# A change to a kernel

A Trainium2 kernel in Tile for eight cores. Each change is traced through the code before it is run; then its result is given, and at the end why.

## The inputs

From the reference program:

~~~python
kernel_name = 'mk_flamingo_gated_d1_seqx_r4_51d8a4'
~~~

The reference program's inputs, by name, type and shape, before any split over the cores:

~~~text
x: bfloat16 [16, 256, 256]
ctx_1024: bfloat16 [16, 256, 256]
g_xattn: bfloat16 [1]
g_ffn: bfloat16 [1]
L0_xattn_Wq: bfloat16 [256, 256]
L0_xattn_bq: bfloat16 [256]
L0_xattn_Wk: bfloat16 [256, 256]
L0_xattn_bk: bfloat16 [256]
L0_xattn_Wv: bfloat16 [256, 256]
L0_xattn_bv: bfloat16 [256]
L0_ffn_router_kernel_DE: bfloat16 [256, 8]
L0_ffn_kernel_gating_EDF: bfloat16 [8, 256, 512]
L0_ffn_kernel_up_EDF: bfloat16 [8, 256, 512]
L0_ffn_kernel_down_EFD: bfloat16 [8, 512, 256]
~~~

## The kernel

This version passes the check below. Lines that stand in the diff are not repeated here, as marked.

~~~python
import concourse.bass as bass
import concourse.tile as tile
from concourse import mybir
F32 = mybir.dt.float32
BF16 = mybir.dt.bfloat16
AF = mybir.ActivationFunctionType
OP = mybir.AluOpType
AX = mybir.AxisListType
PSUM = bass.MemoryType.PSUM
P = 128
D = 256
H = 16
HD = 16
E = 8
F = 512
C = 128
EPS = 1e-5
def input_shard_spec():
    ax = ("core_a", "core_b", "hbm")
    return {"x": (ax, None, None), "ctx_1024": (ax, None, None)}
def kernel(tc, ins, outs):
    nc = tc.nc
    x, ctx = ins["x"], ins["ctx_1024"]
    out = outs[0]
    from contextlib import ExitStack
    I32 = mybir.dt.int32
    U32 = mybir.dt.uint32
    F16 = mybir.dt.float16
    ET = mybir.EngineType
    with ExitStack() as st:
        const = st.enter_context(tc.tile_pool(name="const", bufs=1))
        wpool = st.enter_context(tc.tile_pool(name="wpool", bufs=1))
        act = st.enter_context(tc.tile_pool(name="act", bufs=1))
        work = st.enter_context(tc.tile_pool(name="work", bufs=2))
        ps_s = st.enter_context(tc.tile_pool(name="ps_s", bufs=2, space=PSUM))
        ps_o = st.enter_context(tc.tile_pool(name="ps_o", bufs=1, space=PSUM))
        ps_m = st.enter_context(tc.tile_pool(name="ps_m", bufs=2, space=PSUM))
        def ctile(pool, shape, dt, name):
            return pool.tile(shape, dt, name=name, tag=name)
        def wtile(shape, dt, name, bufs=2):
            return work.tile(shape, dt, name=name, tag=name, bufs=bufs)
        def psum_m(shape, dt):
            return ps_m.tile(shape, dt, name="pm", tag="m")
        def psum_s(shape, dt=F32):
            return ps_s.tile(shape, dt, name="sc", tag="sc")
        def psum_o(shape=(P, 2, 512)):
            return ps_o.tile(list(shape), F32, name="po", tag="po")
        xt = ctile(act, [P, 2, 2, D], BF16, "xt")
        ct = ctile(act, [P, 2, 2, D], BF16, "ct")
        brow = ctile(const, [2, H, 32], BF16, "brow")
        gt = ctile(const, [P, 2], BF16, "gt")
# ... lines 52 to 77 stand in the diff
            u_ = ctile(wpool, [P, 2, F], BF16, f"wu{e}")
            d_ = ctile(wpool, [P, 4, D], BF16, f"wd{e}")
            nc.sync.dma_start(out=g_[:], in_=ins["L0_ffn_kernel_gating_EDF"][e].rearrange("(k p) f -> p k f", p=P))
            nc.sync.dma_start(out=u_[:], in_=ins["L0_ffn_kernel_up_EDF"][e].rearrange("(k p) f -> p k f", p=P))
            nc.sync.dma_start(out=d_[:], in_=ins["L0_ffn_kernel_down_EFD"][e].rearrange("(k p) d -> p k d", p=P))
# ... lines 83 to 128 stand in the diff
                ev(out=dst[:, :, :, 0:HD], in_=pt[:].rearrange("p k (h i) -> p k h i", h=H))
        def xpose(src, b, dst, ev):
# ... lines 131 to 385 stand in the diff
            cc.remote_dma_broadcast_einops(every[:], mine[:].rearrange("p b j d -> p (b j d)"), remote_sem=recv,
                                           repeat="R p f -> S p R f")
            cc.wait_inc(recv, 16, acquire=[every[:]])
        ov = out.rearrange("(r b) (p j) d -> b p r (j d)", b=2, j=2)
        for b in range(2):
            nc.sync.dma_start(out=ov[b], in_=every[:].rearrange("p r (b f) -> b p r f", b=2)[b])
~~~

## The check

Each version is built for the chip and then run in the instruction-level simulator with its race detector on. The run must end, and the outputs must be finite and agree with the reference within bounds. A version can fail by a data race, a semaphore race, a deadlock, NaN or inf, wrong values, a read of memory that it has not written, or a refusal by the build. The simulator fills memory that was never written with NaN and refuses most reads of bytes that still belong to an earlier tile. Tile gives a tile its slot at its first write; tiles of one tag take their slots in the order in which the code first writes them, while other ready work may be reordered; a deadlock over slots is found when the kernel is built.

## Change 1, to the kernel above

~~~diff
--- before.py
+++ after.py
@@ -52,26 +52,64 @@
         bvb = ctile(const, [P, D], BF16, "bvb")
         wr = ctile(const, [P, 2, E], BF16, "wr")
         w_in = {n: ctile(wpool, [P, 2, D], BF16, "raw" + n) for n in ("Wk", "Wq", "Wv")}
-        nc.vector.memset(brow[:], 0.0)
-        def ldw(n):
-            nc.scalar.dma_start(out=w_in[n][:], in_=ins["L0_xattn_" + n].rearrange("(k p) d -> p k d", p=P))
+        wqp = ctile(wpool, [P, 2, H, 32], BF16, "wqp")
+        wkp = ctile(wpool, [P, 2, H, 32], BF16, "wkp")
+        wvT = ctile(wpool, [P, 2, D], BF16, "wvT")
+        ident = ctile(const, [P, P], BF16, "ident")
+        mhalf = ctile(const, [P, 2], F32, "mhalf")
+        va = ctile(act, [P, 2, 2, H, HD + 1], BF16, "va")
+        tg = ctile(const, [P, 2], F32, "tg")
+        dume = ctile(const, [P, 1], F32, "dume")
+        warm = ctile(const, [P, 512], BF16, "warm")
+        bqk = ctile(const, [P, 4, 2], F32, "bqk")
+        cT = ctile(act, [P, 2, 4, P], BF16, "cT")
+        xnT = ctile(act, [P, 2, 4, P], BF16, "xnT")
+        qT = ctile(act, [P, 2, 4, 2 * P], BF16, "qT")
+        kT = ctile(act, [P, 2, 4, 2 * P], BF16, "kT")
+        x1 = ctile(act, [P, 2, 2, D], F32, "x1")
+        mine = ctile(act, [P, 2, 2, D], BF16, "mine")
+        xb = ctile(act, [P, 2, 2, D], F32, "xb")
+        tbv = ctile(const, [P, D], F32, "tbv")
+        identf = ctile(const, [P, P], F32, "identf")
+        onesf = ctile(const, [P, P], F32, "onesf")
+        tri = ctile(const, [P, P], BF16, "tri")
+        ones = ctile(const, [P, P], BF16, "ones")
+        iotac = ctile(const, [P, C], BF16, "iotac")
+        iota8 = ctile(const, [P, E], F32, "iota8")
+        wrc = ctile(const, [P, 2, E], F32, "wrc")
+        wrf = ctile(const, [P, 2, E], F32, "wrf")
+        V, A, T, G = nc.vector, nc.scalar, nc.tensor, nc.gpsimd
+        MS = tc.manual_schedule(engines={ET.PE, ET.Activation, ET.DVE, ET.Pool, ET.SP})
+        MS.__enter__()
+        def ldw(eng, n):
+            eng.dma_start(out=w_in[n][:], in_=ins["L0_xattn_" + n].rearrange("(k p) d -> p k d", p=P))
         def ldx(b):
             nc.sync.dma_start(out=xt[:, b], in_=x[b].rearrange("(p j) d -> p j d", j=2))
         def ldc(b):
             nc.sync.dma_start(out=ct[:, b], in_=ctx[b].rearrange("(p j) d -> p j d", j=2))
+        V.memset(warm[:], 1.0)
+        V.memset(brow[:], 0.0)
+        V.memset(wkp[:], 0.0)
+        V.memset(wqp[:], 0.0)
+        V.memset(dume[:], 0.0)
         ldx(0)
-        ldw("Wk")
+        ldw(A, "Wk")
         ldc(0)
-        ldw("Wq")
+        ldw(A, "Wq")
+        G.memset(ident[:], 0.0)
+        G.affine_select(out=ident[:], in_=ident[:], compare_op=OP.not_equal, fill=1.0, base=0,
+                        pattern=[[-1, P]], channel_multiplier=1)
+        G.memset(mhalf[:], -0.5)
         nc.sync.dma_start(out=brow[0:1, :, 0:HD], in_=ins["L0_xattn_bq"].rearrange("(o h i) -> o h i", o=1, h=H))
         nc.sync.dma_start(out=brow[1:2, :, 0:HD], in_=ins["L0_xattn_bk"].rearrange("(o h i) -> o h i", o=1, h=H))
-        ldw("Wv")
+        A.activation(dume[:], dume[:], AF.Exp)
+        ldw(nc.sync, "Wv")
         nc.sync.dma_start(out=gt[:, 0:1], in_=ins["g_xattn"][:].partition_broadcast(P))
         ldx(1)
         ldc(1)
         nc.sync.dma_start(out=bvb[:], in_=ins["L0_xattn_bv"][:].partition_broadcast(P))
+        nc.sync.dma_start(out=wr[:], in_=ins["L0_ffn_router_kernel_DE"].rearrange("(k p) e -> p k e", p=P))
         nc.sync.dma_start(out=gt[:, 1:2], in_=ins["g_ffn"][:].partition_broadcast(P))
-        nc.sync.dma_start(out=wr[:], in_=ins["L0_ffn_router_kernel_DE"].rearrange("(k p) e -> p k e", p=P))
         wg, wu, wd = [], [], []
         for e in range(E):
             g_ = ctile(wpool, [P, 2, F], BF16, f"wg{e}")
@@ -83,46 +121,33 @@
             wg.append(g_)
             wu.append(u_)
             wd.append(d_)
-        wqp = ctile(wpool, [P, 2, H, 32], BF16, "wqp")
-        wkp = ctile(wpool, [P, 2, H, 32], BF16, "wkp")
-        wvT = ctile(wpool, [P, 2, D], BF16, "wvT")
-        nc.vector.memset(wkp[:], 0.0)
-        nc.vector.memset(wqp[:], 0.0)
-        dume = ctile(const, [P, 1], F32, "dume")
-        nc.vector.memset(dume[:], 0.0)
-        nc.scalar.activation(dume[:], dume[:], AF.Exp)
-        ident = ctile(const, [P, P], BF16, "ident")
-        nc.gpsimd.memset(ident[:], 0.0)
-        nc.gpsimd.affine_select(out=ident[:], in_=ident[:], compare_op=OP.not_equal, fill=1.0, base=0,
-                                pattern=[[-1, P]], channel_multiplier=1)
-        mhalf = ctile(const, [P, 2], F32, "mhalf")
-        nc.gpsimd.memset(mhalf[:], -0.5)
-        va = ctile(act, [P, 2, 2, H, HD + 1], BF16, "va")
-        nc.gpsimd.memset(va[:, :, :, :, HD:HD + 1], 1.0)
-        tg = ctile(const, [P, 2], F32, "tg")
-        def layernorm(srcs, tagp):
+        def vcopy(out, in_):
+            V.tensor_copy(out=out, in_=in_)
+        def acopy(out, in_):
+            A.copy(out=out, in_=in_)
+        def ln_stats(srcs, tagp):
             n = len(srcs)
             mv = wtile([P, n, 2], F32, "mv" + tagp)
             bs = wtile([P, n, 6], F32, "bs" + tagp)
             for i, s in enumerate(srcs):
-                nc.vector.bn_stats(out=bs[:, i], in_=s)
-                nc.vector.bn_aggr(out=mv[:, i, :], in_=bs[:, i])
+                V.bn_stats(out=bs[:, i], in_=s)
+            for i, s in enumerate(srcs):
+                V.bn_aggr(out=mv[:, i, :], in_=bs[:, i])
             ve = wtile([P, n], F32, "ve" + tagp)
-            nc.vector.tensor_scalar(out=ve[:], in0=mv[:, :, 1], scalar1=EPS, scalar2=None, op0=OP.add)
+            V.tensor_scalar(out=ve[:], in0=mv[:, :, 1], scalar1=EPS, scalar2=None, op0=OP.add)
             rs = wtile([P, n], F32, "rs" + tagp)
-            nc.gpsimd.tensor_tensor(out=rs[:], in0=ve[:], in1=mhalf[:, 0:n], op=OP.pow)
+            G.tensor_tensor(out=rs[:], in0=ve[:], in1=mhalf[:, 0:n], op=OP.pow)
             return mv, rs
-        bqk = ctile(const, [P, 4, 2], F32, "bqk")
-        cT = ctile(act, [P, 2, 4, P], BF16, "cT")
-        xnT = ctile(act, [P, 2, 4, P], BF16, "xnT")
-        qT = ctile(act, [P, 2, 4, 2 * P], BF16, "qT")
-        kT = ctile(act, [P, 2, 4, 2 * P], BF16, "kT")
+        def ln_apply(dst, srcs, mv, rs):
+            for j, s in enumerate(srcs):
+                V.tensor_scalar(out=dst[:, j], in0=s, scalar1=mv[:, j, 0:1], scalar2=rs[:, j:j + 1],
+                                op0=OP.subtract, op1=OP.mult)
         def w_transposes(n, dst, ev):
             pt = psum_m([P, 2, D], BF16)
             for dk in range(2):
                 for ek in range(2):
-                    nc.tensor.transpose(out=pt[:, dk, ek * P:(ek + 1) * P],
-                                        in_=w_in[n][:, ek, dk * P:(dk + 1) * P], identity=ident[:])
+                    T.transpose(out=pt[:, dk, ek * P:(ek + 1) * P], in_=w_in[n][:, ek, dk * P:(dk + 1) * P],
+                                identity=ident[:])
             if n == "Wv":
                 ev(out=dst[:], in_=pt[:])
             else:
@@ -131,255 +156,315 @@
             pt = psum_m([P, 2, 2, P], BF16)
             for j in range(2):
                 for dk in range(2):
-                    nc.tensor.transpose(out=pt[:, dk, j], in_=src[:, j, dk * P:(dk + 1) * P], identity=ident[:])
+                    T.transpose(out=pt[:, dk, j], in_=src[:, j, dk * P:(dk + 1) * P], identity=ident[:])
             ev(out=dst[:, :, 2 * b:2 * b + 2], in_=pt[:])
-        def proj(b, dst, wp, src, bi, alloc, ng, engs):
-            for g0 in range(0, 4, ng):
-                pp = alloc([P, ng, 2 * P], F32)
-                for gg in range(ng):
-                    g = g0 + gg
-                    for dk in range(2):
-                        nc.tensor.matmul(pp[:, gg], lhsT=wp[:, dk, 4 * g:4 * g + 4].rearrange("p h i -> p (h i)"),
-                                         rhs=src[:, dk, 2 * b:2 * b + 2].rearrange("p j t -> p (j t)"),
-                                         start=(dk == 0), stop=(dk == 1))
-                for gg in range(ng):
-                    g = g0 + gg
-                    if engs[g] == "v":
-                        nc.vector.tensor_scalar(out=dst[:, b, g], in0=pp[:, gg], scalar1=bqk[:, g, bi:bi + 1],
-                                                scalar2=None, op0=OP.add)
-                    else:
-                        nc.scalar.activation(dst[:, b, g], pp[:, gg], AF.Identity, bias=bqk[:, g, bi:bi + 1])
-        def ln1(b):
-            mv, rs = layernorm([xt[:, b, j] for j in range(2)], "1")
-            xn = wtile([P, 2, D], BF16, "xn")
-            for j in range(2):
-                nc.vector.tensor_scalar(out=xn[:, j], in0=xt[:, b, j], scalar1=mv[:, j, 0:1],
-                                        scalar2=rs[:, j:j + 1], op0=OP.subtract, op1=OP.mult)
-            return xn
+        def proj(b, dst, wp, src, bi, alloc, g0, ng, engs):
+            pp = alloc([P, ng, 2 * P], F32)
+            for gg in range(ng):
+                g = g0 + gg
+                for dk in range(2):
+                    T.matmul(pp[:, gg], lhsT=wp[:, dk, 4 * g:4 * g + 4].rearrange("p h i -> p (h i)"),
+                             rhs=src[:, dk, 2 * b:2 * b + 2].rearrange("p j t -> p (j t)"),
+                             start=(dk == 0), stop=(dk == 1))
+            for gg in range(ng):
+                g = g0 + gg
+                if engs[gg] == "v":
+                    V.tensor_scalar(out=dst[:, b, g], in0=pp[:, gg], scalar1=bqk[:, g, bi:bi + 1],
+                                    scalar2=None, op0=OP.add)
+                else:
+                    A.activation(dst[:, b, g], pp[:, gg], AF.Identity, bias=bqk[:, g, bi:bi + 1])
         def vproj(b):
             pv = psum_m([P, 2, D], F32)
             for j in range(2):
                 for dk in range(2):
-                    nc.tensor.matmul(pv[:, j], lhsT=cT[:, dk, 2 * b + j], rhs=wvT[:, dk],
-                                     start=(dk == 0), stop=(dk == 1))
-            nc.vector.tensor_scalar(out=va[:, b, :, :, 0:HD], in0=pv[:].rearrange("p j (h i) -> p j h i", h=H),
-                                    scalar1=tg[:, 0:1], scalar2=None, op0=OP.mult)
-        vcopy = nc.vector.tensor_copy
-        def acopy(out, in_):
-            nc.scalar.copy(out=out, in_=in_)
-        xn0 = ln1(0)
+                    T.matmul(pv[:, j], lhsT=cT[:, dk, 2 * b + j], rhs=wvT[:, dk], start=(dk == 0), stop=(dk == 1))
+            V.tensor_scalar(out=va[:, b, :, :, 0:HD], in0=pv[:].rearrange("p j (h i) -> p j h i", h=H),
+                            scalar1=tg[:, 0:1], scalar2=None, op0=OP.mult)
+        pwm_ = psum_s([P, 512])
+        for i in range(6):
+            T.matmul(pwm_[:], lhsT=warm[:, 0:P], rhs=warm[:], start=True, stop=True)
+        mv0, rs0 = ln_stats([xt[:, 0, j] for j in range(2)], "1")
         w_transposes("Wk", wkp, acopy)
         xpose(ct[:, 0], 0, cT, acopy)
-        w_transposes("Wq", wqp, vcopy)
+        w_transposes("Wq", wqp, acopy)
         pb = psum_m([P, 4, 2], BF16)
         for g in range(4):
-            nc.tensor.transpose(out=pb[:, g, :], in_=brow[:, 4 * g:4 * g + 4, :].rearrange("o h i -> o (h i)"),
-                                identity=ident[0:2, 0:2])
+            T.transpose(out=pb[:, g, :], in_=brow[:, 4 * g:4 * g + 4, :].rearrange("o h i -> o (h i)"),
+                        identity=ident[0:2, 0:2])
+        xn0 = wtile([P, 2, D], BF16, "xn")
+        ln_apply(xn0, [xt[:, 0, j] for j in range(2)], mv0, rs0)
         vcopy(out=bqk[:], in_=pb[:])
+        proj(0, kT, wkp, cT, 1, psum_s, 0, 4, "aaaa")
         xpose(xn0, 0, xnT, vcopy)
-        proj(0, kT, wkp, cT, 1, psum_s, 4, "svvv")
-        proj(0, qT, wqp, xnT, 0, psum_s, 4, "vsss")
+        proj(0, qT, wqp, xnT, 0, psum_s, 0, 4, "vvvv")
         w_transposes("Wv", wvT, vcopy)
-        nc.scalar.activation(tg[:, 0:1], gt[:, 0:1], AF.Tanh)
-        vproj(0)
-        x1 = ctile(act, [P, 2, 2, D], F32, "x1")
-        mine = ctile(act, [P, 2, 2, D], BF16, "mine")
-        xb = ctile(act, [P, 2, 2, D], F32, "xb")
-        def attention(b):
-            po = psum_o()
-            pov = po[:, :, 0:H * (HD + 1)].rearrange("p j (h i) -> p j h i", h=H)
-            for hp in range(8):
-                g, hh = divmod(hp * 2, 4)
-                sc = psum_s([P, 2, 2, 2 * P])
-                for kt in range(2):
-                    for i in range(2):
-                        r = 32 * (hh + i)
-                        nc.tensor.matmul(sc[:, i, kt], lhsT=kT[r:r + 32, b, g, kt * P:(kt + 1) * P],
-                                         rhs=qT[r:r + 32, b, g, :], start=True, stop=True)
-                pr = wtile([P, 2, 2, 2 * P], BF16, "pr", 3)
-                nc.scalar.activation(pr[:], sc[:], AF.Exp, scale=0.25)
+        G.memset(va[:, :, :, :, HD:HD + 1], 1.0)
+        G.tensor_copy(out=identf[:], in_=ident[:])
+        G.memset(onesf[:], 1.0 / D)
+        G.memset(tri[:], 1.0)
+        G.affine_select(out=tri[:], in_=tri[:], compare_op=OP.is_gt, fill=0.0, base=0,
+                        pattern=[[1, P]], channel_multiplier=-1)
+        G.affine_select(out=tri[:], in_=tri[:], compare_op=OP.not_equal, fill=512.0, base=0,
+                        pattern=[[-1, P]], channel_multiplier=1)
+        G.memset(ones[:], 1.0)
+        G.iota(iotac[:], pattern=[[1, C]], base=0, channel_multiplier=0, allow_small_or_imprecise_dtypes=True)
+        G.iota(iota8[:], pattern=[[1, E]], base=0, channel_multiplier=0, allow_small_or_imprecise_dtypes=True)
+        po = {}
+        def scores(b, hp):
+            g, hh = divmod(hp * 2, 4)
+            sc = psum_s([P, 2, 2, 2 * P])
+            for kt in range(2):
                 for i in range(2):
-                    h = hp * 2 + i
+                    r = 32 * (hh + i)
+                    T.matmul(sc[:, i, kt], lhsT=kT[r:r + 32, b, g, kt * P:(kt + 1) * P],
+                             rhs=qT[r:r + 32, b, g, :], start=True, stop=True)
+            pr = wtile([P, 2, 2, 2 * P], BF16, "pr", 3)
+            A.activation(pr[:], sc[:], AF.Exp, scale=0.25)
+            return pr
+        def av(b, hp, pr):
+            if hp == 0:
+                po[b] = psum_o()
+            pov = po[b][:, :, 0:H * (HD + 1)].rearrange("p j (h i) -> p j h i", h=H)
+            for i in range(2):
+                h = hp * 2 + i
+                for j in range(2):
+                    for kt in range(2):
+                        T.matmul(pov[:, j, h], lhsT=pr[:, i, kt, j * P:(j + 1) * P], rhs=va[:, b, kt, h],
+                                 start=(kt == 0), stop=(kt == 1))
+        def attn_out(b):
+            pov = po[b][:, :, 0:H * (HD + 1)].rearrange("p j (h i) -> p j h i", h=H)
+            rl = wtile([P, 2, H], F32, "rl")
+            V.reciprocal(out=rl[:], in_=pov[:, :, :, HD])
+            at = wtile([P, 2, H, HD], F32, "at")
+            V.tensor_tensor(out=at[:], in0=pov[:, :, :, 0:HD],
+                            in1=rl[:].unsqueeze(3).to_broadcast([P, 2, H, HD]), op=OP.mult)
+            V.tensor_tensor(out=x1[:, b], in0=at[:].rearrange("p j h i -> p j (h i)"), in1=xb[:, b], op=OP.add)
+        def route_steps(b, big):
+            R = {}
+            def s0():
+                ptf = psum_m([P, 2, 2, P], F32)
+                for j in range(2):
+                    for dk in range(2):
+                        T.transpose(out=ptf[:, dk, j], in_=x1[:, b, j, dk * P:(dk + 1) * P], identity=identf[:])
+                x1T = wtile([P, 2, 2, P], F32, "x1T")
+                big(out=x1T[:], in_=ptf[:])
+                R["x1T"] = x1T
+                R["mv"], R["rs"] = ln_stats([x1[:, b, j] for j in range(2)], "2")
+            def s1():
+                pl = psum_m([P, 2, E], F32)
+                for j in range(2):
+                    for dk in range(2):
+                        T.matmul(pl[:, j], lhsT=R["x1T"][:, dk, j], rhs=wrc[:, dk], start=(dk == 0), stop=(dk == 1))
+                lg = wtile([P, 2, E], F32, "lg")
+                vcopy(out=lg[:], in_=pl[:])
+                mx = wtile([P, 2, 8], F32, "mx")
+                ix = wtile([P, 2, 8], U32, "ix")
+                for j in range(2):
+                    V.max(out=mx[:, j], in_=lg[:, j])
+                for j in range(2):
+                    V.max_index(out=ix[:, j], in_max=mx[:, j], in_values=lg[:, j])
+                ixf = wtile([P, 2, 2], F32, "ixf")
+                vcopy(out=ixf[:], in_=ix[:, :, 0:2])
+                E12 = wtile([P, 2, 2, E], F32, "E12")
+                V.tensor_tensor(out=E12[:].rearrange("p j k e -> p (j k) e"),
+                                in0=iota8[:].unsqueeze(1).to_broadcast([P, 4, E]),
+                                in1=ixf[:].rearrange("p j k -> p (j k)").unsqueeze(2).to_broadcast([P, 4, E]),
+                                op=OP.is_equal)
+                m2 = wtile([P, 2, E], BF16, "m2")
+                V.tensor_tensor(out=m2[:], in0=E12[:, :, 0], in1=E12[:, :, 1], op=OP.add)
+                hi = wtile([P, 2, D], BF16, "hi")
+                ln_apply(hi, [x1[:, b, j] for j in range(2)], R["mv"], R["rs"])
+                zz = wtile([P, 2, 8], F32, "zz")
+                G.tensor_tensor(out=zz[:], in0=mx[:], in1=mx[:, :, 0:1].to_broadcast([P, 2, 8]), op=OP.subtract)
+                G.tensor_tensor(out=zz[:], in0=zz[:], in1=R["rs"][:].unsqueeze(2).to_broadcast([P, 2, 8]), op=OP.mult)
+                R.update(m2=m2, E12=E12, hi=hi, zz=zz)
+            def s2():
+                m2 = R["m2"]
+                pp = psum_m([P, 3, E], F32)
+                T.matmul(pp[:, 0], lhsT=tri[:], rhs=m2[:, 0], start=True, stop=True)
+                T.matmul(pp[:, 1], lhsT=ones[:], rhs=m2[:, 0], start=True, stop=False)
+                T.matmul(pp[:, 1], lhsT=tri[:], rhs=m2[:, 1], start=False, stop=True)
+                for j in range(2):
+                    T.matmul(pp[:, 2], lhsT=ones[:], rhs=m2[:, j], start=(j == 0), stop=(j == 1))
+                pos = wtile([P, 3, E], F32, "pos")
+                V.tensor_scalar(out=pos[:], in0=pp[:], scalar1=-512.0, scalar2=None, op0=OP.add)
+                nn = wtile([1, E], I32, "nn")
+                V.tensor_scalar(out=nn[:], in0=pos[0:1, 2], scalar1=512.0, scalar2=None, op0=OP.add)
+                S = wtile([P, 2, E, C], BF16, "S")
+                for e in range(E):
                     for j in range(2):
-                        for kt in range(2):
-                            nc.tensor.matmul(pov[:, j, h], lhsT=pr[:, i, kt, j * P:(j + 1) * P], rhs=va[:, b, kt, h],
-                                             start=(kt == 0), stop=(kt == 1))
-            rl = wtile([P, 2, H], F32, "rl")
-            nc.vector.reciprocal(out=rl[:], in_=pov[:, :, :, HD])
-            at = wtile([P, 2, H, HD], F32, "at")
-            nc.vector.tensor_tensor(out=at[:], in0=pov[:, :, :, 0:HD],
-                                    in1=rl[:].unsqueeze(3).to_broadcast([P, 2, H, HD]), op=OP.mult)
-            nc.vector.tensor_tensor(out=x1[:, b], in0=at[:].rearrange("p j h i -> p j (h i)"), in1=xb[:, b],
-                                    op=OP.add)
-        tbv = ctile(const, [P, D], F32, "tbv")
-        nc.gpsimd.tensor_scalar(out=tbv[:], in0=bvb[:], scalar1=tg[:, 0:1], scalar2=None, op0=OP.mult)
-        for b in range(2):
-            for j in range(2):
-                nc.gpsimd.tensor_tensor(out=xb[:, b, j], in0=xt[:, b, j], in1=tbv[:], op=OP.add)
-        attention(0)
-        xn1 = ln1(1)
-        xpose(ct[:, 1], 1, cT, vcopy)
-        xpose(xn1, 1, xnT, vcopy)
-        proj(1, kT, wkp, cT, 1, psum_m, 2, "vvvv")
-        proj(1, qT, wqp, xnT, 0, psum_m, 2, "vvvv")
-        vproj(1)
-        identf = ctile(const, [P, P], F32, "identf")
-        nc.gpsimd.tensor_copy(out=identf[:], in_=ident[:])
-        onesf = ctile(const, [P, P], F32, "onesf")
-        nc.gpsimd.memset(onesf[:], 1.0 / D)
-        tri = ctile(const, [P, P], BF16, "tri")
-        nc.gpsimd.memset(tri[:], 1.0)
-        nc.gpsimd.affine_select(out=tri[:], in_=tri[:], compare_op=OP.is_gt, fill=0.0, base=0,
-                                pattern=[[1, P]], channel_multiplier=-1)
-        nc.gpsimd.affine_select(out=tri[:], in_=tri[:], compare_op=OP.not_equal, fill=512.0, base=0,
-                                pattern=[[-1, P]], channel_multiplier=1)
-        ones = ctile(const, [P, P], BF16, "ones")
-        nc.gpsimd.memset(ones[:], 1.0)
-        iotac = ctile(const, [P, C], F16, "iotac")
-        nc.gpsimd.iota(iotac[:], pattern=[[1, C]], base=512, channel_multiplier=0,
-                       allow_small_or_imprecise_dtypes=True)
-        iota8 = ctile(const, [P, E], F32, "iota8")
-        nc.gpsimd.iota(iota8[:], pattern=[[1, E]], base=0, channel_multiplier=0,
-                       allow_small_or_imprecise_dtypes=True)
-        wrc = ctile(const, [P, 2, E], F32, "wrc")
-        wrf = ctile(const, [P, 2, E], F32, "wrf")
-        nc.gpsimd.tensor_copy(out=wrf[:], in_=wr[:])
-        pwm = psum_m([P, E], F32)
-        for dk in range(2):
-            nc.tensor.matmul(pwm[:], lhsT=onesf[:], rhs=wrf[:, dk], start=(dk == 0), stop=(dk == 1))
-        nc.vector.tensor_tensor(out=wrc[:], in0=wrf[:], in1=pwm[:].unsqueeze(1).to_broadcast([P, 2, E]),
-                                op=OP.subtract)
-        attention(1)
-        nc.scalar.activation(tg[:, 1:2], gt[:, 1:2], AF.Tanh)
-        def route(b):
-            R = {}
-            ptf = psum_m([P, 2, 2, P], F32)
-            for j in range(2):
-                for dk in range(2):
-                    nc.tensor.transpose(out=ptf[:, dk, j], in_=x1[:, b, j, dk * P:(dk + 1) * P], identity=identf[:])
-            x1T = wtile([P, 2, 2, P], F32, "x1T")
-            vcopy(out=x1T[:], in_=ptf[:])
-            pl = psum_m([P, 2, E], F32)
-            for j in range(2):
-                for dk in range(2):
-                    nc.tensor.matmul(pl[:, j], lhsT=x1T[:, dk, j], rhs=wrc[:, dk], start=(dk == 0), stop=(dk == 1))
-            mv, rs = layernorm([x1[:, b, j] for j in range(2)], "2")
-            lg = wtile([P, 2, E], F32, "lg")
-            vcopy(out=lg[:], in_=pl[:])
-            mx = wtile([P, 2, 8], F32, "mx")
-            ix = wtile([P, 2, 8], U32, "ix")
-            for j in range(2):
-                nc.vector.max(out=mx[:, j], in_=lg[:, j])
-                nc.vector.max_index(out=ix[:, j], in_max=mx[:, j], in_values=lg[:, j])
-            ixf = wtile([P, 2, 2], F32, "ixf")
-            vcopy(out=ixf[:], in_=ix[:, :, 0:2])
-            E12 = wtile([P, 2, 2, E], F32, "E12")
-            nc.vector.tensor_tensor(out=E12[:].rearrange("p j k e -> p (j k) e"),
-                                    in0=iota8[:].unsqueeze(1).to_broadcast([P, 4, E]),
-                                    in1=ixf[:].rearrange("p j k -> p (j k)").unsqueeze(2).to_broadcast([P, 4, E]),
-                                    op=OP.is_equal)
-            m2 = wtile([P, 2, E], BF16, "m2")
-            nc.vector.tensor_tensor(out=m2[:], in0=E12[:, :, 0], in1=E12[:, :, 1], op=OP.add)
-            pp = psum_m([P, 3, E], F32)
-            nc.tensor.matmul(pp[:, 0], lhsT=tri[:], rhs=m2[:, 0], start=True, stop=True)
-            nc.tensor.matmul(pp[:, 1], lhsT=ones[:], rhs=m2[:, 0], start=True, stop=False)
-            nc.tensor.matmul(pp[:, 1], lhsT=tri[:], rhs=m2[:, 1], start=False, stop=True)
-            for j in range(2):
-                nc.tensor.matmul(pp[:, 2], lhsT=ones[:], rhs=m2[:, j], start=(j == 0), stop=(j == 1))
-            pos = wtile([P, 3, E], F32, "pos")
-            vcopy(out=pos[:], in_=pp[:])
-            S = wtile([P, 2, E, C], BF16, "S")
-            for e in range(E):
-                for j in range(2):
-                    nc.vector.tensor_scalar(out=S[:, j, e], in0=iotac[:], scalar1=pos[:, j, e:e + 1], scalar2=None,
-                                            op0=OP.is_equal)
-            hi = wtile([P, 2, D], BF16, "hi")
-            for j in range(2):
-                nc.vector.tensor_scalar(out=hi[:, j], in0=x1[:, b, j], scalar1=mv[:, j, 0:1],
-                                        scalar2=rs[:, j:j + 1], op0=OP.subtract, op1=OP.mult)
-            zz = wtile([P, 2, 8], F32, "zz")
-            nc.gpsimd.tensor_tensor(out=zz[:], in0=mx[:], in1=mx[:, :, 0:1].to_broadcast([P, 2, 8]), op=OP.subtract)
-            nc.gpsimd.tensor_tensor(out=zz[:], in0=zz[:], in1=rs[:].unsqueeze(2).to_broadcast([P, 2, 8]), op=OP.mult)
-            tz = wtile([P, 2, 8], F32, "tz")
-            nc.scalar.activation(tz[:], zz[:], AF.Tanh, scale=0.5)
-            dn = wtile([P, 2, 8], F32, "dn")
-            nc.vector.tensor_scalar(out=dn[:], in0=tz[:], scalar1=-1.0, scalar2=1.0, op0=OP.mult, op1=OP.add)
-            nc.vector.reciprocal(out=dn[:], in_=dn[:])
-            es = wtile([P, 2, 8], F32, "es")
-            nc.vector.scalar_tensor_tensor(out=es[:], in0=tz[:], scalar=1.0, in1=dn[:], op0=OP.add, op1=OP.mult)
-            p1 = wtile([P, 2], F32, "p1")
-            nc.vector.tensor_reduce(out=p1[:], in_=es[:], axis=AX.X, op=OP.add)
-            nc.vector.reciprocal(out=p1[:], in_=p1[:])
-            dd = wtile([P, 2], F32, "dd")
-            nc.vector.scalar_tensor_tensor(out=dd[:], in0=es[:, :, 1], scalar=-1.0, in1=p1[:], op0=OP.add, op1=OP.mult)
-            th = wtile([P, 2], F32, "th")
-            nc.scalar.activation(th[:], dd[:], AF.Tanh, scale=-0.5)
-            w12 = wtile([P, 2, 2], F32, "w12")
-            nc.gpsimd.tensor_scalar(out=w12[:, :, 0], in0=th[:], scalar1=0.5, scalar2=0.5, op0=OP.mult, op1=OP.add)
-            nc.gpsimd.tensor_scalar(out=w12[:, :, 1], in0=th[:], scalar1=-0.5, scalar2=0.5, op0=OP.mult, op1=OP.add)
-            wa = wtile([P, 2, 2, E], F32, "wa")
-            nc.gpsimd.tensor_tensor(out=wa[:].rearrange("p j k e -> p (j k) e"),
-                                    in0=E12[:].rearrange("p j k e -> p (j k) e"),
-                                    in1=w12[:].rearrange("p j k -> p (j k)").unsqueeze(2).to_broadcast([P, 4, E]),
-                                    op=OP.mult)
-            wt = wtile([P, 2, E], BF16, "wt")
-            nc.gpsimd.tensor_tensor(out=wt[:], in0=wa[:, :, 0], in1=wa[:, :, 1], op=OP.add)
-            xg = wtile([P, 2, E, C], BF16, "xg")
-            for eg in range(2):
-                for m in range(2):
-                    pg = psum_m([P, 4, C], F32)
-                    for j in range(2):
-                        nc.tensor.matmul(pg[:].rearrange("p e c -> p (e c)"), lhsT=hi[:, j, m * P:(m + 1) * P],
-                                         rhs=S[:, j, 4 * eg:4 * eg + 4].rearrange("p e c -> p (e c)"),
-                                         start=(j == 0), stop=(j == 1))
-                    (vcopy if m == 0 else acopy)(out=xg[:, m, 4 * eg:4 * eg + 4], in_=pg[:])
+                        V.tensor_scalar(out=S[:, j, e], in0=iotac[:], scalar1=pos[:, j, e:e + 1], scalar2=None,
+                                        op0=OP.is_equal)
+                R.update(pos=pos, nn=nn, S=S)
+            def s3():
+                tz = wtile([P, 2, 8], F32, "tz")
+                A.activation(tz[:], R["zz"][:], AF.Tanh, scale=0.5)
+                dn = wtile([P, 2, 8], F32, "dn")
+                V.tensor_scalar(out=dn[:], in0=tz[:], scalar1=-1.0, scalar2=1.0, op0=OP.mult, op1=OP.add)
+                V.reciprocal(out=dn[:], in_=dn[:])
+                es = wtile([P, 2, 8], F32, "es")
+                V.scalar_tensor_tensor(out=es[:], in0=tz[:], scalar=1.0, in1=dn[:], op0=OP.add, op1=OP.mult)
+                p1 = wtile([P, 2], F32, "p1")
+                V.tensor_reduce(out=p1[:], in_=es[:], axis=AX.X, op=OP.add)
+                V.reciprocal(out=p1[:], in_=p1[:])
+                dd = wtile([P, 2], F32, "dd")
+                V.scalar_tensor_tensor(out=dd[:], in0=es[:, :, 1], scalar=-1.0, in1=p1[:], op0=OP.add, op1=OP.mult)
+                R["dd"] = dd
+            def s4():
+                th = wtile([P, 2], F32, "th")
+                A.activation(th[:], R["dd"][:], AF.Tanh, scale=-0.5)
+                w12 = wtile([P, 2, 2], F32, "w12")
+                G.tensor_scalar(out=w12[:, :, 0], in0=th[:], scalar1=0.5, scalar2=0.5, op0=OP.mult, op1=OP.add)
+                G.tensor_scalar(out=w12[:, :, 1], in0=th[:], scalar1=-0.5, scalar2=0.5, op0=OP.mult, op1=OP.add)
+                wa = wtile([P, 2, 2, E], F32, "wa")
+                G.tensor_tensor(out=wa[:].rearrange("p j k e -> p (j k) e"),
+                                in0=R["E12"][:].rearrange("p j k e -> p (j k) e"),
+                                in1=w12[:].rearrange("p j k -> p (j k)").unsqueeze(2).to_broadcast([P, 4, E]),
+                                op=OP.mult)
+                wt = wtile([P, 2, E], BF16, "wt")
+                G.tensor_tensor(out=wt[:], in0=wa[:, :, 0], in1=wa[:, :, 1], op=OP.add)
+                R["wt"] = wt
+            return R, [s0, s1, s2, s3, s4]
+        def gather(R, eg, evs):
+            if eg == 0:
+                R["xg"] = wtile([P, 2, E, C], BF16, "xg")
+            for m in range(2):
+                pg = psum_m([P, 4, C], F32)
+                for j in range(2):
+                    T.matmul(pg[:].rearrange("p e c -> p (e c)"), lhsT=R["hi"][:, j, m * P:(m + 1) * P],
+                             rhs=R["S"][:, j, 4 * eg:4 * eg + 4].rearrange("p e c -> p (e c)"),
+                             start=(j == 0), stop=(j == 1))
+                evs[m](out=R["xg"][:, m, 4 * eg:4 * eg + 4], in_=pg[:])
+        def slot_weights(R):
             pw = psum_m([P, E], F32)
             for e in range(E):
                 for j in range(2):
-                    nc.tensor.matmul(pw[:, e:e + 1], lhsT=S[:, j, e], rhs=wt[:, j, e:e + 1], start=(j == 0), stop=(j == 1))
-            wsl = wtile([P, E], F32, "wsl")
-            vcopy(out=wsl[:], in_=pw[:])
-            R.update(xg=xg, S=S, wsl=wsl, pos=pos)
-            return R
-        def scat_t(R):
-            ST = wtile([P, E, 2, P], BF16, "ST")
-            for eg in range(2):
-                pt = psum_m([P, 4, 2, P], BF16)
-                for ei in range(4):
-                    for j in range(2):
-                        nc.tensor.transpose(out=pt[:, ei, j], in_=R["S"][:, j, 4 * eg + ei], identity=ident[:])
-                (vcopy if eg else acopy)(out=ST[:, 4 * eg:4 * eg + 4], in_=pt[:])
-            R["ST"] = ST
-        def experts(b, R):
-            xg, wsl = R["xg"], R["wsl"]
-            ys = wtile([P, E, D], BF16, "ys")
-            for e in range(E):
-                pgu = psum_s([P, 2, 4, C])
-                for gu, w in ((0, wg), (1, wu)):
-                    for f in range(4):
-                        for dk in range(2):
-                            nc.tensor.matmul(pgu[:, gu, f], lhsT=w[e][:, dk, f * P:(f + 1) * P], rhs=xg[:, dk, e],
-                                             start=(dk == 0), stop=(dk == 1))
-                sg = wtile([P, 4, C], BF16, "sg", 3)
-                nc.scalar.activation(sg[:], pgu[:, 0], AF.Silu)
-                hT = wtile([P, 4, C], BF16, "hT", 3)
-                nc.vector.tensor_tensor(out=hT[:], in0=pgu[:, 1], in1=sg[:], op=OP.mult)
-                py = psum_m([P, D], F32)
+                    T.matmul(pw[:, e:e + 1], lhsT=R["S"][:, j, e], rhs=R["wt"][:, j, e:e + 1],
+                             start=(j == 0), stop=(j == 1))
+            R["wsl"] = wtile([P, E], F32, "wsl")
+            vcopy(out=R["wsl"][:], in_=pw[:])
+        def scat_t(R, eg, ev):
+            if eg == 0:
+                R["ST"] = wtile([P, E, 2, P], BF16, "ST")
+            pt = psum_m([P, 4, 2, P], BF16)
+            for ei in range(4):
+                for j in range(2):
+                    T.transpose(out=pt[:, ei, j], in_=R["S"][:, j, 4 * eg + ei], identity=ident[:])
+            ev(out=R["ST"][:, 4 * eg:4 * eg + 4], in_=pt[:])
+        def ffn_in(R, e):
+            pgu = psum_s([P, 2, 4, C])
+            for gu, w in ((0, wg), (1, wu)):
                 for f in range(4):
-                    nc.tensor.matmul(py[:], lhsT=hT[:, f], rhs=wd[e][:, f], start=(f == 0), stop=(f == 3))
-                nc.scalar.activation(ys[:, e], py[:], AF.Copy, scale=wsl[:, e:e + 1])
-            pf = psum_o()
+                    for dk in range(2):
+                        T.matmul(pgu[:, gu, f], lhsT=w[e][:, dk, f * P:(f + 1) * P], rhs=R["xg"][:, dk, e],
+                                 start=(dk == 0), stop=(dk == 1))
+            sg = wtile([P, 4, C], BF16, "sg", 3)
+            A.activation(sg[:], pgu[:, 0], AF.Silu)
+            hT = wtile([P, 4, C], BF16, "hT", 3)
+            V.tensor_tensor(out=hT[:], in0=pgu[:, 1], in1=sg[:], op=OP.mult)
+            return hT
+        def ffn_out(R, e, hT):
+            if e == 0:
+                R["ys"] = wtile([P, E, D], BF16, "ys")
+            py = psum_m([P, D], F32)
+            for f in range(4):
+                T.matmul(py[:], lhsT=hT[:, f], rhs=wd[e][:, f], start=(f == 0), stop=(f == 3))
+            A.activation(R["ys"][:, e], py[:], AF.Copy, scale=R["wsl"][:, e:e + 1])
+        def scatter(R, e):
+            if e == 0:
+                R["pf"] = psum_o()
             for j in range(2):
-                for e in range(E):
-                    nc.tensor.matmul(pf[:, j, 0:D], lhsT=R["ST"][:, e, j], rhs=ys[:, e], start=(e == 0), stop=(e == E - 1))
-                nc.vector.scalar_tensor_tensor(out=mine[:, b, j], in0=pf[:, j, 0:D], scalar=tg[:, 1:2], in1=x1[:, b, j],
-                                               op0=OP.mult, op1=OP.add)
-        R0 = route(0)
-        scat_t(R0)
-        R1 = route(1)
-        experts(0, R0)
-        scat_t(R1)
-        experts(1, R1)
+                T.matmul(R["pf"][:, j, 0:D], lhsT=R["ST"][:, e, j], rhs=R["ys"][:, e], start=(e == 0), stop=(e == E - 1))
+        def finish(b, R):
+            for j in range(2):
+                V.scalar_tensor_tensor(out=mine[:, b, j], in0=R["pf"][:, j, 0:D], scalar=tg[:, 1:2], in1=x1[:, b, j],
+                                       op0=OP.mult, op1=OP.add)
+        mv1 = {}
+        def b1_ln():
+            mv1["s"] = ln_stats([xt[:, 1, j] for j in range(2)], "1")
+        def b1_xn():
+            mv1["xn"] = wtile([P, 2, D], BF16, "xn")
+            ln_apply(mv1["xn"], [xt[:, 1, j] for j in range(2)], *mv1["s"])
+        def xb_prep():
+            G.tensor_scalar(out=tbv[:], in0=bvb[:], scalar1=tg[:, 0:1], scalar2=None, op0=OP.mult)
+            for b in range(2):
+                for j in range(2):
+                    G.tensor_tensor(out=xb[:, b, j], in0=xt[:, b, j], in1=tbv[:], op=OP.add)
+            G.tensor_copy(out=wrf[:], in_=wr[:])
+        def router_centre():
+            pwm = psum_m([P, E], F32)
+            for dk in range(2):
+                T.matmul(pwm[:], lhsT=onesf[:], rhs=wrf[:, dk], start=(dk == 0), stop=(dk == 1))
+            V.tensor_tensor(out=wrc[:], in0=wrf[:], in1=pwm[:].unsqueeze(1).to_broadcast([P, 2, E]), op=OP.subtract)
+        R0, r0 = route_steps(0, vcopy)
+        R1, r1 = route_steps(1, acopy)
+        def tanh0():
+            A.activation(tg[:, 0:1], gt[:, 0:1], AF.Tanh)
+        fill = {
+            0: [tanh0, lambda: vproj(0), b1_ln],
+            1: [xb_prep, lambda: xpose(ct[:, 1], 1, cT, vcopy)],
+            2: [b1_xn, lambda: proj(1, kT, wkp, cT, 1, psum_m, 0, 2, "vv")],
+            3: [lambda: xpose(mv1["xn"], 1, xnT, vcopy)],
+            4: [lambda: proj(1, kT, wkp, cT, 1, psum_m, 2, 2, "vv")],
+            5: [lambda: proj(1, qT, wqp, xnT, 0, psum_m, 0, 2, "vv")],
+            6: [lambda: proj(1, qT, wqp, xnT, 0, psum_m, 2, 2, "vv"), lambda: vproj(1)],
+            7: [lambda: attn_out(0)],
+            8: [router_centre],
+            9: [],
+            10: [r0[0]],
+            11: [],
+            12: [r0[1]],
+            13: [],
+            14: [r0[2]],
+            15: [r0[3]],
+        }
+        prs = {}
+        N = 16
+        prs[0] = scores(0, 0)
+        for p in range(N):
+            if p + 1 < N:
+                prs[p + 1] = scores((p + 1) // 8, (p + 1) % 8)
+            if p == 0:
+                for f in fill[0]:
+                    f()
+            av(p // 8, p % 8, prs.pop(p))
+            if p > 0:
+                for f in fill[p]:
+                    f()
+        r0[4]()
+        A.activation(tg[:, 1:2], gt[:, 1:2], AF.Tanh)
+        gather(R0, 0, (vcopy, acopy))
+        attn_out(1)
+        gather(R0, 1, (vcopy, acopy))
+        r1[0]()
+        slot_weights(R0)
+        def moe(b, R, fill):
+            hs = {}
+            for s in range(E + 2):
+                if s < E:
+                    hs[s] = ffn_in(R, s)
+                for f in fill.get(s, ()):
+                    f()
+                if 0 <= s - 1 < E:
+                    ffn_out(R, s - 1, hs.pop(s - 1))
+                if 0 <= s - 2 < E:
+                    scatter(R, s - 2)
+            finish(b, R)
+        moe(0, R0, {
+            0: [lambda: scat_t(R0, 0, vcopy)],
+            1: [r1[1], lambda: scat_t(R0, 1, acopy)],
+            2: [],
+            3: [r1[2]],
+            4: [r1[3]],
+            5: [r1[4]],
+            6: [lambda: gather(R1, 0, (vcopy, acopy))],
+            7: [lambda: gather(R1, 1, (vcopy, acopy)), lambda: slot_weights(R1)],
+        })
+        moe(1, R1, {
+            0: [lambda: scat_t(R1, 0, vcopy)],
+            1: [lambda: scat_t(R1, 1, acopy)],
+        })
+        MS.__exit__(None, None, None)
         every = ctile(act, [P, 8, 1024], BF16, "every")
         with tc.collective(replica_groups=[list(range(8))], shared_outs=[every[:]], sems=1) as cc:
             (recv,) = cc.sems
~~~

### Trace

1. The hunks in order.
 - Hunk 1 moves the `ctile` calls up, aliases the engines as `V, A, T, G`, and enters `tc.manual_schedule` over five engines. It adds `warm`, changes `iotac` from F16 to BF16, moves the Wv load to the SP queue and swaps two loads.
 - Hunk 2 turns `layernorm` into `ln_stats` and adds `ln_apply`.
 - Hunk 3 gives `proj` a `g0` and adds six warm-up matmuls on tag "sc". It cuts attention, routing, gather, expert and scatter work into small functions, run from the tables `fill` and `moe`. `pos` now subtracts 512, `nn` is new, and the `iotac` base goes from 512 to 0. It leaves the manual schedule before `every`.

2. PSUM space. `psum_s` tiles reach [P,2,2,256] F32, 4 KiB or two banks, times 2 bufs: four banks. `psum_o` [P,2,512] F32 is two banks. `psum_m` peaks at 2 KiB (`pt` [P,4,2,P] BF16, `pg` [P,4,C] F32), times 2: two banks. That fills all eight, as it did before. SBUF grows by `warm`, 1 KiB, and by `nn`; growth is small.

3. Does the 512 arithmetic still select the right slot? `tri` starts at 1. The `is_gt` select with value col − row keeps the strict upper part, and the second select puts 512 on the diagonal. `pp[:, 0]` is therefore the number of earlier selected tokens, plus 512 where the token itself is selected. Less 512, a selected token gives its slot 0, 1, ... and an unselected one gives count − 512, at most 256 − 512, which is negative. `iotac` holds 0..127, all exact in BF16, whereas 512..639 would not have been exact. For j = 1 the `ones` matmul on `m2[:, 0]` adds the first half's total, so the slots continue. `S` matches the old one element for element.

4. `nn` reads `pos[0:1, 2]`, written just before as part of `out=pos[:]`, and writes I32 on VectorE. Nothing reads it. Its operand is in SBUF at partition 0, so it is a harmless leftover.

5. Accumulation bits. In `pp`, column 0 closes before column 1 starts, column 1's two matmuls are adjacent, then column 2 runs. The Trainium skill's PSUM page says a start flag clears bits for the whole bank, not data, so finished columns keep their values. `scatter` is the new danger: its groups stay open from `e == 0` to `e == 7`, with gate, up and down matmuls between. `R["pf"][:, j, 0:D]` lies in a [P,2,512] F32 tile, so j = 0 and j = 1 are in separate banks; the matmuls between write "sc" and "m" banks. No foreign start flag reaches either bank.

6. Manual order fixes each queue to code order, so could a slot wait on a later instruction? Tag "m": every user (`xpose`, `proj`, `vproj`, `gather`, `slot_weights`, `scat_t`, `ffn_out`, the route steps) evacuates its tile in the same function. Tag "sc": `scores` ends with Exp, and `ffn_in` ends with the Silu and the multiply. The warm tile has only its six matmuls; it takes one slot, the K projection the other, and the Q projection can follow the released first one.

7. Tag "po" has one buffer. At p = 7, `av(0,7)` runs, then `fill[7]` runs `attn_out(0)`. At p = 8, `av(1,0)` calls `psum_o()`, after those reads. `attn_out(1)` stands before `moe(0)`, whose `scatter(R0,0)` at s = 2 takes the slot. `finish(0)` ends `moe(0)`, before `moe(1)` takes it at its s = 2. Every release lies behind the next first write.

8. Work tags. "pr" has three buffers: at p = 3, `scores(0,4)` is emitted before `av(0,3)`, so two are live. "hT" likewise has two live: `ffn_in(s)` before `ffn_out(s-1)`. Batch tags such as "S", "xg", "ST", "hi", "ys", "rs2" are allocated once per batch with two buffers. R1's `xg` at s = 6 coexists with R0's. No cycle appears.

9. Does each read follow its write in code order? First trip: `scores(0,0)` reads `kT[..0]` and `qT[..0]`, both projected with ng = 4. At p = 0 the fill precedes `av`: `tanh0` writes `tg[:, 0:1]`, `vproj(0)` writes `va`, and the ones column was set earlier by `G.memset`. `wvT` is filled earlier too. Middle trip: `scores(1,0)` is emitted at p = 7. `fill[1]` wrote `cT`, 2 and 4 wrote K groups 0–3, 3 wrote `xnT` from the `xn` of 2, and 5 and 6 wrote Q groups 0–3; `vproj(1)` is in 6. All four groups of both tensors exist.

10. `attn_out(0)` at 7 reads `xb`, made by `xb_prep` at 1. `router_centre` at 8 uses `wrf` from 1 and `onesf`. `r0[0]` at 10 needs `x1[:, 0]` from 7 and `identf`; `r0[1]` at 12 needs `wrc` from 8; `r0[2]`, `r0[3]` and `r0[4]` follow in turn. `gather(R0, 0)` then has `hi` and `S`; `slot_weights(R0)` has `wt`.

11. Last stage. `moe(0)` has `ST` halves at s = 0 and 1, and `scatter` first reads at s = 2, needing `ys[:, 0]` from s = 1. At s = 9, `ffn_out` is skipped and `scatter(R,7)` closes the groups; then `finish` reads. R1's steps after `r1[0]` run at s = 1, 3, 4, 5, gathers at 6 and 7, before `moe(1)`. Its `scat_t` calls again precede s = 2. `tg[:, 1:2]` was written before both finishes.

12. Row tiles. `sc[:, i, kt]` puts i in its own bank, so the two row groups at r = 32·(hh+i) never share one. The warm matmuls are full 128-row, as is the projection that inherits their bank, and matmuls finish in order.

13. Engine legality. `G` touches only SBUF tiles (`mx`, `rs`, `th`, `E12`, `wrf`, `xt`). VectorE multiplies have one PSUM input (`pgu[:, 1]` with `sg`; `pov` with `rl`). The new `acopy` evacuations read PSUM and write SBUF. `brow` is zeroed before its two DMAs; `dume` is zeroed before Exp; `warm` is written before the matmuls.

14. Same-engine read-after-write is denser now, for example `V.max`, `V.max_index`, `vcopy`. The VectorE page warns that pipeline drain alone does not make that safe. The tiles remain tracked, and the block fixes order; no printed line switches dependency waits off. What `manual_schedule` does is the residual uncertainty.

15. Weighing: no certain fault was met. The riskiest new access is the long-open `pf` accumulation, closed by `psum_o`'s [P,2,512] shape giving each j its own bank, and by `attn_out(1)` preceding it. The forecast is a pass, with a builder objection or a deadlock under the fixed order as the lesser possibilities.

Verdict before the run: it passes the check (chance of passing: 83 in 100).

### Result

The version passed the check.

## Why change 1 passed

A near version deadlocked:

~~~text
concourse.bass_interp.DeadlockException: Deadlock detected!
Tile po_524 (needed by I-525, InstMatmult from kernel.py::232) is waiting for a slot of tag 'po' (without tag= or offset=, a tile's tag is its name) of pool 'ps_o' (bufs=1); all of that tag's slots are held by po_348.
If the tiles on a line above must be live at the same time, raise bufs= for their tag or give some of them another tag.
Core 0, ins I-526, InstMatmult from kernel.py::232 deadlocked waiting for instruction I-525, InstMatmult from kernel.py::232 to start in instruction I-526
[cut]
~~~

From that version to this one:

~~~diff
--- before.py
+++ after.py
@@ -408,8 +408,8 @@
             4: [lambda: proj(1, kT, wkp, cT, 1, psum_m, 2, 2, "vv")],
             5: [lambda: proj(1, qT, wqp, xnT, 0, psum_m, 0, 2, "vv")],
-            6: [lambda: proj(1, qT, wqp, xnT, 0, psum_m, 2, 2, "vv")],
-            7: [lambda: vproj(1)],
+            6: [lambda: proj(1, qT, wqp, xnT, 0, psum_m, 2, 2, "vv"), lambda: vproj(1)],
+            7: [lambda: attn_out(0)],
             8: [router_centre],
-            9: [lambda: attn_out(0)],
+            9: [],
             10: [r0[0]],
             11: [],
~~~

The easiest place to break is the one-buffer tag "po" under a fixed order on each queue. `av(1,0)` at p = 8 first writes the second batch's tile, so the reads of the first must be reachable before it. `7: [lambda: attn_out(0)]` does that: the fill of p = 7 runs after `av(0,7)` and before p = 8, and nothing `attn_out(0)` needs comes later.

In the near version `attn_out(0)` stood in fill 9. The message has `po_524` waiting for the slot held by `po_348`, with an `InstMatmult` stuck. By the hunk headers line 232 is the matmul of `av`, which writes only the two batches' tiles, so `po_348` is batch 0's tile and `po_524` batch 1's. PE then waits in `av(1,0)` for reads that VectorE issues only after `router_centre`'s subtraction. That subtraction waits for `pwm` matmuls queued on PE behind `av(1,0)`. The printed part of the message does not name this VectorE leg, which follows from the code; a version with only `router_centre` moved is not run.

The rule, from the code and the message: with `bufs=1` and fixed queue order, the last reads of a tile must not need, through any queue, an instruction queued behind the next tile's first write. Tile finds this deadlock while building, so the near version gives no program.

On a chip. No chip run of this version is shown, and a pass in the simulator leaves that open.

The trace in hindsight. The forecast was right, and step 7 decided it: `attn_out(0)` at p = 7, `psum_o()` at p = 8.

Its close, "Every release lies behind the next first write", is false as worded: each release comes ahead of it.

Step 14, "Same-engine read-after-write is denser now, for example `V.max`, `V.max_index`", is false: the old loops put each `max_index` straight after its `max`; now another instruction stands between, as with `bn_stats` and `bn_aggr`.

Step 6's list of "every user" of tag "m" omits `w_transposes`, `router_centre` and `pb`, whose `vcopy` stands in the kernel body after `ln_apply`; all three are harmless here. Neither it nor step 7 follows VectorE's queue, through which the near version's cycle runs by the code.

Step 14's doubt about `manual_schedule` rested on unprinted behaviour; the run settles it for the build and simulator only.

To carry over. When a change fixes the order on each engine's queue and a tag has one buffer, follow the reads that free its tile back through every queue, and check that none of them needs an instruction queued after the next tile's first write.
